# A change to a kernel

A Trainium2 kernel in raw Bass. Each change is traced through the code before it is run; then its result is given, and at the end why.

## The inputs

From the reference program:

~~~python
kernel_name = 'mk_flamingo_gated_d1_seqx_r4_a6f72b'
~~~

The reference program's inputs, by name, type and shape:

~~~text
x: float32 [4, 512, 512]
ctx_512: float32 [4, 512, 128]
g_xattn: float32 [1]
g_ffn: float32 [1]
L0_xattn_W_k: float32 [128, 128]
L0_xattn_b_k: float32 [128]
L0_xattn_ln_gamma: float32 [512]
L0_xattn_ln_beta: float32 [512]
L0_ffn_gate_weight: float32 [8, 512]
L0_ffn_w_gate: float32 [8, 352, 512]
L0_ffn_w_up: float32 [8, 352, 512]
L0_ffn_w_down: float32 [8, 512, 352]
L0_ffn_sw_gate: float32 [704, 512]
L0_ffn_sw_up: float32 [704, 512]
L0_ffn_sw_down: float32 [512, 704]
~~~

## The kernel

This version passes the check below. Parts that the changes do not touch are left out, as marked.

~~~python
import concourse.bass as bass
from concourse import mybir
from contextlib import ExitStack
B, I, H = 4, 512, 512
DC = 128
E, F, TOPK = 8, 352, 2
P = 128
T = B * I
NTILE = T // P
NPAIR = NTILE // 2
HC = H // P
FC = -(-F // P)
FP = FC * P
GATE, UP, DOWN = 0, HC * F, 2 * HC * F
UNIT = DOWN + FC * H
QUARTERS = 4
CHUNK = UNIT // QUARTERS
SHARED_UNITS = 2
SHARED_CHUNKS, EXPERT_CHUNKS = SHARED_UNITS * QUARTERS, E * QUARTERS
NCHUNK = SHARED_CHUNKS + EXPERT_CHUNKS
SLOT_TILES = (T * TOPK + E * (P - 1)) // P
AHEAD = 2
TABLE = SLOT_TILES + AHEAD
META_ROWS = E * T + 10 * P
LN_EPS, SIM_EPS = 1e-5, 1e-6
WSCALE = 256.0
def flamingo_block(nc, x, xT, ctxT, wkT, bk, gates, gamma, beta, gwT, wsrc, out):
    fp32, fp16 = mybir.dt.float32, mybir.dt.float16
    i32, u32 = mybir.dt.int32, mybir.dt.uint32
    ALU, ACT, AX = mybir.AluOpType, mybir.ActivationFunctionType, mybir.AxisListType
    ds = bass.ds
    x1_d = nc.dram_tensor("x1_d", (T, H), fp32, kind="Internal").ap()
    hid_d = nc.dram_tensor("hid_d", (T + P, 2 * H), fp16, kind="Internal").ap()
    meta_d = nc.dram_tensor("meta_d", (META_ROWS, 2), i32, kind="Internal").ap()
    def by_tile(ap):
        return ap[0:T, :].rearrange("(n p) d -> n p d", p=P)
    x_pairs = x.rearrange("(n t p) d -> n p t d", t=2, p=P)
    x1_tiles, hid_tiles, out_tiles = by_tile(x1_d), by_tile(hid_d), by_tile(out)
    ctx = ExitStack()
    with ctx:
        def sb(name, shape, dt):
            return ctx.enter_context(nc.sbuf_tensor(name, shape, dt))
        def pb(name, shape, dt):
            return ctx.enter_context(nc.psum_tensor(name, shape, dt))
        def sem(name):
            return ctx.enter_context(nc.semaphore(name))
        ws = sb("ws", [P, SHARED_UNITS, 2, UNIT], fp16)
        wr = sb("wr", [P, E, 2, UNIT], fp16)
        def overlay(expert, offset, words, dt=fp32):
            flat = wr[:, :, :, :].rearrange("p e s n -> p (e s n)")
            at = expert * 2 * UNIT + 2 * offset
            v = flat[:, at:at + 2 * words]
            return v if dt == fp16 else v.bitcast(dt)
        ctx_t = overlay(3, 0, B * I).rearrange("p (b i) -> p b i", b=B)
        x_t = overlay(4, 0, B * HC * I).rearrange("p (b c i) -> p b c i", b=B, c=HC)
        kvc = [overlay(4, B * HC * I, HC * DC).rearrange("p (c d) -> p c d", c=HC),
               overlay(3, B * I + 1312, HC * DC).rearrange("p (c d) -> p c d", c=HC)]
        kvc_t = overlay(6, 0, B * I).rearrange("p (b i) -> p b i", b=B)
        out_t = overlay(6, B * I, B * I).rearrange("p (b i) -> p b i", b=B)
        xb = overlay(6, 2 * B * I, 4 * H).rearrange("p (r t d) -> p r t d", r=2, t=2)
        nb = overlay(6, 2 * B * I + 4 * H, 2 * H).rearrange("p (t d) -> p t d", t=2)
        gamma_b = overlay(6, 2 * B * I + 6 * H, H)
        beta_b = overlay(6, 2 * B * I + 7 * H, H)
        hl0 = overlay(6, 2 * B * I + 8 * H, H, fp16).rearrange("p (s d) -> p s d", s=2)
        stage_s = overlay(1, 0, SHARED_CHUNKS * CHUNK).rearrange("p (c n) -> p c n", c=SHARED_CHUNKS)
        stage = sb("stage", [P, 2, CHUNK], fp32)
        ring = sb("ring", [P, 2, 2, 2, HC, P], fp16)
# ... lines 68 to 87 left out
        tgs = sb("tgs", [P, 1], fp32)
        gw = overlay(3, B * I + 1280, HC * E).rearrange("p (c e) -> p c e", c=HC)
        gwhl = sb("gwhl", [P, 2, HC, E], fp16)
        half_m = sb("half_m", [P, 2], fp32)
# ... lines 92 to 114 left out
        both = sb("both", [P, 2, E], fp16)
        before = sb("before", [P, 3, E], fp16)
# ... lines 117 to 135 left out
        idxg = sb("idxg", [P, 2], i32)
        idxs = sb("idxs", [P, 2], i32)
        cnt = sb("cnt", [1, 2, E], i32)
        tiles = sb("tiles", [1, E], fp32)
        ends = sb("ends", [1, 4, E], fp32)
        iota_s = sb("iota_s", [1, TABLE], fp32)
        tab = sb("tab", [1, 3, TABLE], fp32)
        te = sb("te", [1, TABLE], i32)
        tr = sb("tr", [1, TABLE], i32)
        misc = pb("misc", [P, 512], fp32)
        sim_ps = pb("sim_ps", [P, 2, 512], fp32)
        g_ps = pb("g_ps", [P, 512], fp32)
        u_ps = pb("u_ps", [P, 512], fp32)
        d_ps = pb("d_ps", [P, 512], fp32)
        xt_ps = pb("xt_ps", [P, 2, HC, P], fp16)
        ht_ps = pb("ht_ps", [P, 1024], fp16)
        ht_v = ht_ps[:, 0:2 * FP].rearrange("p (s c n) -> p s c n", s=2, c=FC)
        lg_ps = misc[:, 0:2 * E]
        rk_ps = misc[:, 32:32 + 2 * E]
        tot_ps = misc[:, 64:64 + E]
        prep_ps = [misc, g_ps, u_ps, d_ps]
        past = sim_ps[0:1, 0, 0:TABLE * E].rearrange("p (s e) -> p s e", e=E)
        past_end = sim_ps[0:1, 1, 0:TABLE * E].rearrange("p (s e) -> p s e", e=E)
        d_wk, d_bk, d_gates, d_gb, d_gw = sem("d_wk"), sem("d_bk"), sem("d_gates"), sem("d_gb"), sem("d_gw")
        d_ctx = [sem(f"d_ctx{b}") for b in range(B)]
        d_ws = [sem(f"d_ws{i}") for i in range(SHARED_CHUNKS // 2)]
        d_xt = [sem(f"d_xt{b}") for b in range(B)]
        d_x = [sem(f"d_x{r}") for r in range(2)]
        d_st = [sem(f"d_st{r}") for r in range(2)]
        d_x1w = [sem(f"d_x1w{t}") for t in range(2)]
        d_x1r = [sem(f"d_x1r{t}") for t in range(2)]
        d_hid = [sem(f"d_hid{t}") for t in range(2)]
        d_out = [sem(f"d_out{t}") for t in range(2)]
        d_fill, d_slots, d_add = sem("d_fill"), sem("d_slots"), sem("d_add")
        d_meta = [sem(f"d_meta{r}") for r in range(2)]
        d_gath = [sem(f"d_gath{r}") for r in range(2)]
        p_kv, p_kt, p_ot, p_sim = sem("p_kv"), sem("p_kt"), sem("p_ot"), sem("p_sim")
        p_xt, p_lg, p_rk = sem("p_xt"), sem("p_lg"), sem("p_rk")
        p_g, p_u, p_ht, p_d = sem("p_g"), sem("p_u"), sem("p_ht"), sem("p_d")
        a_kv, a_kc, a_ot, a_tg, a_os = sem("a_kv"), sem("a_kc"), sem("a_ot"), sem("a_tg"), sem("a_os")
        a_th, a_hi, a_exp, a_h, a_hx = sem("a_th"), sem("a_hi"), sem("a_exp"), sem("a_h"), sem("a_hx")
        a_es, a_cs, a_ch, a_wh = sem("a_es"), sem("a_cs"), sem("a_ch"), sem("a_wh")
# ... lines 178 to 186 left out
        def pair_steps(eng, step):
            step(1, 1)
            step(2, 0)
            with eng.Fori(1, NPAIR // 2 - 1) as k:
                step(2 * k + 1, 1)
                step(2 * k + 2, 0)
            step(NPAIR - 1, 1)
        def first_unit(n):
            return 4 * (n - 1) - 1
        def places(n):
            return range(1, 4) if isinstance(n, int) and n == 1 else range(4)
        def slot_steps(eng, step):
            for s in range(3):
                step(s, s % 2)
            with eng.Fori(1, SLOT_TILES // 2) as k:
                step(2 * k + 1, 1)
                step(2 * k + 2, 0)
            step(SLOT_TILES, 1)
        UNITS_SHARED = NTILE * SHARED_UNITS
        @block.sync
        def _(sp):
            def load(to, what, signal):
                sp.dma_start(to, what).then_inc(signal, 16)
            load(wk_sb, wkT, d_wk)
            load(ctx_t[:, 0, :], ctxT[:, 0, :], d_ctx[0])
            load(bk_sb[:, :], bk, d_bk)
            load(x_t[:, 0, :, :], xT[0], d_xt[0])
            load(ctx_t[:, 1, :], ctxT[:, 1, :], d_ctx[1])
            load(xb[:, 0, :, :], x_pairs[0], d_x[0])
            load(ctx_t[:, 2, :], ctxT[:, 2, :], d_ctx[2])
            load(ctx_t[:, 3, :], ctxT[:, 3, :], d_ctx[3])
            load(g_sb[:, :], gates.partition_broadcast(P), d_gates)
            load(gamma_b, gamma.partition_broadcast(P), d_gb)
            load(beta_b, beta.partition_broadcast(P), d_gb)
            for i in range(SHARED_CHUNKS // 2):
                if i > 0:
                    load(x_t[:, i, :, :], xT[i], d_xt[i])
                load(stage_s[:, 2 * i:2 * i + 2, :], wsrc[2 * i:2 * i + 2].rearrange("c p n -> p c n"), d_ws[i])
            load(xb[:, 1, :, :], x_pairs[1], d_x[1])
            load(gw[:, :, :], gwT, d_gw)
            sp.wait_ge(v_const, 1)
            sp.dma_start(meta_d.rearrange("(p c) k -> p (c k)", p=P),
                         fill.rearrange("p c k -> p (c k)")).then_inc(d_fill, 16)
            sp.dma_start(hid_d[T:T + P, :], zero.bitcast(fp16)).then_inc(d_fill, 16)
            sp.dma_start(out[T:T + P, :], zero).then_inc(d_fill, 16)
            def store_x1(n):
                for t in range(2):
                    sp.wait_ge(v_x1, 2 * n + t + 1)
                    sp.dma_start(x1_tiles[ds(2 * n + t, 1)].rearrange("a p d -> p (a d)"), nb[:, t, :])\
                      .then_inc(d_x1w[t], 16)
            def store_tokens(n):
                for t in range(2):
                    sp.wait_ge(g_lx, 2 * n + t + 1)
                    sp.dma_start(hid_tiles[ds(2 * n + t, 1)].rearrange("a p d -> p (a d)"),
                                 hl[t].rearrange("p s d -> p (s d)")).then_inc(d_hid[t], 16)
            def load_x1(m, t):
                if not (isinstance(m, int) and m == 0):
                    sp.wait_ge(d_out[t], 16 * m)
                    sp.sem_inc(sp_held, 1)
                sp.wait_ge(d_x1w[t], 16 * (m + 1))
                sp.dma_start(yb[:, t, :], x1_tiles[ds(2 * m + t, 1)].rearrange("a p d -> p (a d)"))\
                  .then_inc(d_x1r[t], 16)
            def store_out(m, t):
                sp.wait_ge(v_y, 2 * m + t + 1)
                sp.dma_start(out_tiles[ds(2 * m + t, 1)].rearrange("a p d -> p (a d)"), yb[:, t, :])\
                  .then_inc(d_out[t], 16)
            def step(n, r):
                if not (isinstance(n, int) and n == NPAIR - 1):
                    sp.wait_ge(g_lx, 2 * n)
                    sp.dma_start(xb[:, 1 - r, :, :], x_pairs[ds(n + 1, 1)].rearrange("a p t d -> p (a t) d"))\
                      .then_inc(d_x[1 - r], 16)
                load_x1(n - 1, 0)
                if not (isinstance(n, int) and n == 1):
                    store_out(n - 2, 1)
                load_x1(n - 1, 1)
                store_x1(n)
                store_tokens(n)
                store_out(n - 1, 0)
            def load_meta(s, r):
                if not (isinstance(s, int) and s < 2):
                    sp.wait_ge(d_meta[r], 16 * (s // 2) if isinstance(s, int) else 8 * (s - r))
                row = sp.value_load(tr[0:1, ds(s, 1)], min_val=0, max_val=META_ROWS - P)
                sp.dma_start(meta[:, ds(s, 1), :].rearrange("p a k -> p (a k)"), meta_d[ds(row, P), :])\
                  .then_inc(d_meta[r], 16)
# ... lines 271 to 290 left out
        def _(pool):
# ... lines 292 to 308 left out
            pool.wait_ge(g_const, 11)
            def conv_low(n, u):
                pool.wait_ge(a_ch, 4 * (n - 1) + u + 1)
                w = wr[:, ds(n - 1, 1), :, :].rearrange("p a s n -> p (a s) n")
                c = slice(u * CHUNK, (u + 1) * CHUNK)
                pool.tensor_tensor(w[:, 1, c], stage[:, u % 2, :], w[:, 0, c], ALU.subtract).then_inc(g_cl, 1)
            def low_h(U, p):
                pool.wait_ge(a_hi, U + 1)
                pool.tensor_tensor(act_hl[:, p, 1, 0:F], act_h[:, p, :], act_hl[:, p, 0, 0:F], ALU.subtract)\
                    .then_inc(g_lh, 1)
            def root_sims(n):
                pool.wait_ge(v_q, n + 1)
                pool.tensor_tensor(r1[:, :], q1[:, :], half_m[:, :], ALU.pow).then_inc(g_r, 1)
            def root_x1(n):
                pool.wait_ge(v_q2, n + 1)
                pool.tensor_tensor(r2[:, :], q2[:, :], half_m[:, :], ALU.pow).then_inc(g_r2, 1)
            def low_x(n, r):
                for t in range(2):
                    pool.wait_ge(a_hx, 2 * n + t + 1)
                    pool.tensor_tensor(hl[t][:, 1, :], xb[:, r, t, :], hl[t][:, 0, :], ALU.subtract)\
                        .then_inc(g_lx, 1)
            def scatter(m, t):
                pool.wait_ge(v_mt, m + 1)
                pool.sem_inc(pool_held, 1)
                for c in range(2):
                    pool.indirect_dma_start(
                        out=meta_d, out_offset=bass.IndirectOffsetOnAxis(sli[:, c, t:t + 1], 0),
                        in_=mt[:, t, c, :], in_offset=None).then_inc(d_slots, 16)
            def step(n, r):
                U = first_unit(n)
                later = not (isinstance(n, int) and n == 1)
                if later:
                    low_h(U, 1)
                root_sims(n)
                if later:
                    if isinstance(n, int) and n == 2:
                        pool.wait_ge(d_fill, 48)
                    scatter(n - 2, 0)
                conv_low(n, 0)
                low_h(U + 1, 0)
                if later:
                    scatter(n - 2, 1)
                conv_low(n, 1)
                low_h(U + 2, 1)
                root_x1(n)
                conv_low(n, 2)
                low_h(U + 3, 0)
                low_x(n, r)
                conv_low(n, 3)
            root_sims(0)
            root_x1(0)
            low_x(0, 0)
            pair_steps(pool, step)
            def gather(s, r):
                pool.wait_ge(d_meta[r], 16 * (s // 2 + 1) if isinstance(s, int) else 8 * (s - r) + 16)
                if not (isinstance(s, int) and s < 2):
                    pool.wait_ge(p_xt, NTILE + s - 1)
                pool.tensor_copy(idxg[:, r:r + 1], meta[:, ds(s, 1), 0:1].rearrange("p a k -> p (a k)"))\
                    .then_inc(g_ig, 1)
                pool.wait_ge(g_ig, s + 1)
                pool.sem_inc(pool_held, 1)
                pool.indirect_dma_start(
                    out=gath[:, r, :, :].rearrange("p s d -> p (s d)"), out_offset=None, in_=hid_d,
                    in_offset=bass.IndirectOffsetOnAxis(idxg[:, r:r + 1], 0)).then_inc(d_gath[r], 16)
            U = first_unit(NPAIR)
# ... lines 374 to 387 left out
            def slot_step(s, r):
                if not (isinstance(s, int) and s == SLOT_TILES):
                    gather(s + 2, r)
                    low_h(UNITS_SHARED + s, r)
                if not (isinstance(s, int) and s == 0):
                    pool.tensor_copy(idxs[:, 1 - r:2 - r], meta[:, ds(s - 1, 1), 0:1].rearrange("p a k -> p (a k)"))\
                        .then_inc(g_is, 1)
# ... lines 395 to 407 left out
        def _(act):
            def prep_kv(b):
                if b == 0:
                    act.wait_ge(d_bk, 16)
                act.wait_ge(p_kv, b + 1)
                act.activation(kvc_t[:, b, :], prep_ps[b][:, :], ACT.Identity, bias=bk_sb[:, 0:1],
                               accum_out=ksum[:, b:b + 1]).then_inc(a_kv, 1)
            def prep_kc(b):
                act.wait_ge(p_kt, b + 1)
                if b >= 2:
                    act.wait_ge(p_ot, b - 1)
                act.activation(kvc[b % 2].rearrange("p c d -> p (c d)"), prep_ps[b][:, :], ACT.Copy).then_inc(a_kc, 1)
            def prep_ot(b):
                act.wait_ge(p_ot, b + 1)
                act.activation(out_t[:, b, :], prep_ps[b][:, :], ACT.Copy).then_inc(a_ot, 1)
            def columns(n, r):
                act.wait_ge(a_ot, n // 2 + 1 if isinstance(n, int) else B)
                if not (isinstance(n, int) and n == 0):
                    act.wait_ge(p_sim, 2 * n)
                cols = out_t[:, n // 2, :] if isinstance(n, int) else \
                    out_t[:, ds((n - r) // 2, 1), :].rearrange("p a i -> p (a i)")
                act.activation(outs.rearrange("p t i -> p (t i)"), cols[:, 2 * P * r:2 * P * (r + 1)],
                               ACT.Copy).then_inc(a_os, 1)
            def exp_sims(n):
                act.wait_ge(v_nm, n + 1)
                for t in range(2):
                    act.activation(nb[:, t, :], nb[:, t, :], ACT.Exp, bias=ntop[:, t:t + 1],
                                   accum_out=esum[:, t:t + 1]).then_inc(a_exp, 1)
            def exp_router(m):
                act.wait_ge(v_nl, m + 1)
                for t in range(2):
                    act.activation(es[:, t, :], s8[:, t, :], ACT.Exp, bias=nl[:, t:t + 1], scale=1.0 / WSCALE,
                                   accum_out=ez[:, t:t + 1]).then_inc(a_es, 1)
            def norm(n, r):
                act.wait_ge(v_ln, n + 1)
                for t in range(2):
                    act.activation(xb[:, r, t, :], nb[:, t, :], ACT.Identity, bias=nmr[:, t:t + 1],
                                   scale=r2[:, t:t + 1]).then_inc(a_h, 1)
                    act.wait_ge(a_h, 2 * n + t + 1)
                    if not (isinstance(n, int) and n == 0):
                        act.wait_ge(p_xt, 2 * n - 1 + t)
                        act.wait_ge(d_hid[t], 16 * n)
                    act.activation(hl[t][:, 0, :], xb[:, r, t, :], ACT.Copy).then_inc(a_hx, 1)
            def shared_high(c):
                act.wait_ge(d_ws[c // 2], 16)
                act.activation(ws[:, c // QUARTERS, 0, (c % QUARTERS) * CHUNK:(c % QUARTERS + 1) * CHUNK],
                               stage_s[:, c, :], ACT.Copy, scale=WSCALE).then_inc(a_wh, 1)
            def conv(n, u):
                c = 4 * (n - 1) + u
                act.wait_ge(d_st[u % 2], 16 * (2 * (n - 1) + u // 2 + 1))
                if u == 0 and isinstance(n, int):
                    if n == 2:
                        act.wait_ge(v_wl, SHARED_CHUNKS)
                    if n == NPAIR - 1:
                        act.wait_ge(p_sim, 2 * NPAIR)
                        act.wait_ge(a_os, NPAIR)
                        act.wait_ge(g_lx, 2 * (NPAIR - 1))
                    if n == NPAIR:
                        act.wait_ge(p_xt, NTILE)
                        act.wait_ge(g_lx, NTILE)
                        act.wait_ge(d_hid[0], 16 * NPAIR)
                        for t in range(2):
                            act.wait_ge(d_x1w[t], 16 * NPAIR)
                w = wr[:, ds(n - 1, 1), :, :].rearrange("p a s n -> p (a s) n")
                high = w[:, 0, u * CHUNK:(u + 1) * CHUNK]
                if isinstance(n, int) and n == NPAIR:
                    act.activation(high, stage[:, u % 2, :], ACT.Copy, scale=WSCALE).then_inc(a_ch, 1)
                else:
                    act.activation(stage[:, u % 2, :], stage[:, u % 2, :], ACT.Copy, scale=WSCALE).then_inc(a_cs, 1)
                    act.wait_ge(a_cs, c + 1)
                    act.activation(high, stage[:, u % 2, :], ACT.Copy).then_inc(a_ch, 1)
                if isinstance(n, int) and (c == 0 or c == EXPERT_CHUNKS - 1):
                    return
                if isinstance(n, int) and n == NPAIR and u > 0:
                    act.wait_ge(v_cl, u)
                else:
                    act.wait_ge(g_cl, c)
                act.dma_start(stage[:, (u + 1) % 2, :], wsrc[ds(SHARED_CHUNKS + c + 1, 1)].rearrange("a p n -> p (a n)"))\
                   .then_inc(d_st[(u + 1) % 2], 16)
            def mlp_act(U, p):
                act.wait_ge(p_g, U + 1)
                act.activation(act_h[:, p, :], g_ps[:, 0:F], ACT.Tanh, scale=0.5 / WSCALE).then_inc(a_th, 1)
                act.wait_ge(v_h, U + 1)
                act.activation(act_hl[:, p, 0, 0:F], act_h[:, p, :], ACT.Copy).then_inc(a_hi, 1)
            def step(n, r):
                U = first_unit(n)
                if not (isinstance(n, int) and n == 1):
                    mlp_act(U, 1)
                    conv(n, 0)
                mlp_act(U + 1, 0)
                if isinstance(n, int) and n == 1:
                    prep_ot(B - 1)
                    conv(n, 0)
                exp_sims(n)
                conv(n, 1)
                if not (isinstance(n, int) and n == NPAIR - 1):
                    columns(n + 1, 1 - r)
                mlp_act(U + 2, 1)
                exp_router(n - 1)
                conv(n, 2)
                mlp_act(U + 3, 0)
                norm(n, r)
                conv(n, 3)
            prep_kv(0)
            prep_kv(1)
            prep_kc(0)
            act.wait_ge(d_gates, 16)
            act.activation(tg[:, :], g_sb[:, :], ACT.Tanh).then_inc(a_tg, 1)
            prep_kv(2)
            prep_ot(0)
            columns(0, 0)
            prep_kv(3)
            prep_kc(1)
            shared_high(0)
            prep_ot(1)
            shared_high(1)
            exp_sims(0)
            columns(1, 1)
            prep_kc(2)
            shared_high(2)
            shared_high(3)
            norm(0, 0)
            prep_ot(2)
            prep_kc(3)
            for c in range(4, SHARED_CHUNKS):
                shared_high(c)
            for c in range(2):
                act.dma_start(stage[:, c, :], wsrc[SHARED_CHUNKS + c]).then_inc(d_st[c], 16)
            pair_steps(act, step)
            U = first_unit(NPAIR)
            mlp_act(U, 1)
            conv(NPAIR, 0)
            exp_router(NPAIR - 1)
            mlp_act(U + 1, 0)
            conv(NPAIR, 1)
            mlp_act(U + 2, 1)
            conv(NPAIR, 2)
            mlp_act(U + 3, 0)
            conv(NPAIR, 3)
            mlp_act(U + 4, 1)
            def slot_step(s, r):
                if not (isinstance(s, int) and s == SLOT_TILES):
                    mlp_act(UNITS_SHARED + s, r)
                if isinstance(s, int) and s == 0:
                    act.wait_ge(v_y, NTILE)
                    act.dma_start(out_tiles[NTILE - 1], yb[:, 1, :]).then_inc(d_out[1], 16)
            slot_steps(act, slot_step)
        @block.vector
        def _(dve):
            chain = {"base": 0, "n": 0}
            def tick(ins):
                chain["n"] += 1
                ins.then_inc(v_chain, 1)
            def settle():
                dve.wait_ge(v_chain, chain["base"] + chain["n"])
            def held():
                dve.sem_inc(dve_held, 1)
# ... lines 565 to 573 left out
            dve.tensor_scalar(fill[:, :, 0], filla, float(T), None, ALU.add).then_inc(v_const, 1)
            def center(b):
                dve.wait_ge(a_kv, b + 1)
                tick(dve.tensor_scalar(kmean[:, b:b + 1], ksum[:, b:b + 1], -1.0 / I, None, ALU.mult))
                settle()
                dve.tensor_scalar(kvc_t[:, b, :], kvc_t[:, b, :], kmean[:, b:b + 1], None, ALU.add).then_inc(v_kc, 1)
            def router_weights():
                dve.wait_ge(d_gw, 16)
                tick(dve.tensor_scalar(gwhl[:, 0, :, :], gw[:, :, :], WSCALE, None, ALU.mult))
                settle()
                dve.scalar_tensor_tensor(gwhl[:, 1, :, :].rearrange("p c e -> p (c e)"),
                                         gw[:, :, :].rearrange("p c e -> p (c e)"), WSCALE,
                                         gwhl[:, 0, :, :].rearrange("p c e -> p (c e)"),
                                         ALU.mult, ALU.subtract).then_inc(v_gw, 1)
            def shared_low(c):
                dve.wait_ge(a_wh, c + 1)
                w = ws[:, c // QUARTERS, :, (c % QUARTERS) * CHUNK:(c % QUARTERS + 1) * CHUNK]
                dve.scalar_tensor_tensor(w[:, 1, :], stage_s[:, c, :], WSCALE, w[:, 0, :],
                                         ALU.mult, ALU.subtract).then_inc(v_wl, 1)
            def last_low(u):
                dve.wait_ge(a_ch, EXPERT_CHUNKS - QUARTERS + u + 1)
                w = wr[:, E - 1, :, u * CHUNK:(u + 1) * CHUNK]
                dve.scalar_tensor_tensor(w[:, 1, :], stage[:, u % 2, :], WSCALE, w[:, 0, :],
                                         ALU.mult, ALU.subtract).then_inc(v_cl, 1)
            def mlp_hidden(U, p):
                dve.wait_ge(a_th, U + 1)
                tick(dve.scalar_tensor_tensor(act_h[:, p, :], act_h[:, p, :], 1.0, g_ps[:, 0:F], ALU.add, ALU.mult))
                settle()
                dve.wait_ge(p_u, U + 1)
                dve.scalar_tensor_tensor(act_h[:, p, :], act_h[:, p, :], 0.5 / WSCALE ** 2, u_ps[:, 0:F],
                                         ALU.mult, ALU.mult).then_inc(v_h, 1)
            def hidden_out(U, p):
                dve.wait_ge(p_ht, U + 1)
                dve.tensor_copy(act_t[:, p, :, :, :], ht_v).then_inc(v_ht, 1)
            def shared_out(m, t):
                dve.wait_ge(p_d, 4 * m + 2 * t + 2)
                dve.wait_ge(d_x1r[t], 16 * (m + 1))
                dve.scalar_tensor_tensor(yb[:, t, :], d_ps[:, :], tgs[:, 0:1], yb[:, t, :], ALU.mult, ALU.add)\
                   .then_inc(v_y, 1)
            def tokens_out(m, t, slot):
                dve.wait_ge(p_xt, 2 * m + t + 1)
                dve.tensor_copy(ring[:, slot, t, :, :, :], xt_ps[:, :, :, :]).then_inc(v_xt, 1)
            def attention_stats(n, r):
                dve.wait_ge(d_x[r], 16 * (n // 2 + 1) if isinstance(n, int) else 8 * (n - r) + 16)
                for t in range(2):
                    tick(dve.bn_stats(stx[:, t, :], xb[:, r, t, :]))
                for t in range(2):
                    dve.wait_ge(p_sim, 2 * n + t + 1)
                    tick(dve.bn_stats(sts[:, t, :], sim_ps[:, t, :]))
            def attention_scale():
                settle()
                held()
                for t in range(2):
                    tick(dve.bn_aggr(mvx[:, t, :], stx[:, t, :]))
                    tick(dve.bn_aggr(mvs[:, t, :], sts[:, t, :]))
                settle()
                tick(dve.tensor_scalar(q1a[:, :], mvx[:, :, 1], LN_EPS, SIM_EPS * H, ALU.add, ALU.mult))
                settle()
                dve.tensor_tensor(q1[:, :], q1a[:, :], mvs[:, :, 1], ALU.add).then_inc(v_q, 1)
            def attention_logits(n):
                dve.wait_ge(g_r, n + 1)
                if isinstance(n, int) and n == 0:
                    dve.wait_ge(d_gb, 32)
                for t in range(2):
                    if not (isinstance(n, int) and n == 0):
                        dve.wait_ge(d_x1w[t], 16 * n)
                    dve.scalar_tensor_tensor(nb[:, t, :], sim_ps[:, t, :], r1[:, t:t + 1], gamma_b,
                                             ALU.mult, ALU.mult).then_inc(v_n, 1)
                for t in range(2):
                    dve.wait_ge(v_n, 2 * n + t + 1)
                    held()
                    tick(dve.tensor_tensor_reduce(out=nb[:, t, :], in0=nb[:, t, :], in1=beta_b, scale=1.0,
                                                  scalar=-3.0e38, op0=ALU.add, op1=ALU.max,
                                                  accum_out=top[:, t:t + 1]))
                settle()
                dve.tensor_scalar(ntop[:, :], top[:, :], -1.0, None, ALU.mult).then_inc(v_nm, 1)
            def attention_add(n, r):
                dve.wait_ge(a_exp, 2 * n + 2)
                tick(dve.reciprocal(rsum[:, :], esum[:, :]))
                settle()
                tick(dve.tensor_scalar(coef[:, :], rsum[:, :], tg[:, 0:1], None, ALU.mult))
                settle()
                for t in range(2):
                    dve.scalar_tensor_tensor(nb[:, t, :], nb[:, t, :], coef[:, t:t + 1], xb[:, r, t, :],
                                             ALU.mult, ALU.add).then_inc(v_x1, 1)
                for t in range(2):
                    dve.wait_ge(v_x1, 2 * n + t + 1)
                    tick(dve.bn_stats(st1[:, t, :], nb[:, t, :]))
                settle()
                held()
                for t in range(2):
                    tick(dve.bn_aggr(mv1[:, t, :], st1[:, t, :]))
                settle()
                dve.tensor_scalar(q2[:, :], mv1[:, :, 1], LN_EPS, None, ALU.add).then_inc(v_q2, 1)
            def attention_norm(n):
                dve.wait_ge(g_r2, n + 1)
                dve.scalar_tensor_tensor(nmr[:, :], mv1[:, :, 0], -1.0, r2[:, :], ALU.mult, ALU.mult).then_inc(v_ln, 1)
# ... lines 671 to 694 left out
            def route_place(m):
# ... lines 696 to 710 left out
                settle()
                if not (isinstance(m, int) and m == 0):
                    dve.wait_ge(d_slots, 64 * m)
                tick(dve.tensor_copy(sli[:, :, :], slf[:, :, :]))
# ... lines 715 to 744 left out
                tick(dve.tensor_reduce(tab[:, 1, :], past_end, AX.X, ALU.max))
                settle()
                tick(dve.tensor_scalar(te[:, :], tab[:, 0, :], float(E - 1), None, ALU.min))
                tick(dve.tensor_tensor(tab[:, 2, :], iota_s[:, :], tab[:, 1, :], ALU.subtract))
                settle()
                tick(dve.tensor_scalar(tab[:, 2, :], tab[:, 2, :], float(P), None, ALU.mult))
                settle()
                dve.scalar_tensor_tensor(tr[:, :], tab[:, 0, :], float(T), tab[:, 2, :], ALU.mult, ALU.add)\
                   .then_inc(v_tab, 1)
            def step(n, r):
                U = first_unit(n)
                later = not (isinstance(n, int) and n == 1)
                if later:
                    attention_stats(n, r)
                    hidden_out(U - 1, 0)
                tokens_out(n - 1, 0, 1 - r)
                if later:
                    mlp_hidden(U, 1)
                tokens_out(n - 1, 1, 1 - r)
                if not later:
                    attention_stats(n, r)
                attention_scale()
                if later:
                    hidden_out(U, 1)
                else:
                    for c in range(5, SHARED_CHUNKS):
                        shared_low(c)
                mlp_hidden(U + 1, 0)
                attention_logits(n)
                if later:
                    shared_out(n - 2, 1)
                route_choose(n - 1)
                hidden_out(U + 1, 0)
                mlp_hidden(U + 2, 1)
                attention_add(n, r)
                hidden_out(U + 2, 1)
                mlp_hidden(U + 3, 0)
                attention_norm(n)
                route_place(n - 1)
                shared_out(n - 1, 0)
            center(0)
            center(1)
            center(2)
            attention_stats(0, 0)
            attention_scale()
            center(3)
            attention_logits(0)
            shared_low(0)
            shared_low(1)
            dve.wait_ge(a_tg, 1)
            tick(dve.tensor_scalar(tgs[:, :], tg[:, 1:2], 1.0 / WSCALE, None, ALU.mult))
            attention_add(0, 0)
            shared_low(2)
            attention_norm(0)
            for c in range(3, 5):
                shared_low(c)
            router_weights()
            STEP_TICKS = 43
            step(1, 1)
            step(2, 0)
            before_loop = chain["n"]
            with dve.Fori(1, NPAIR // 2 - 1) as k:
                chain["base"], chain["n"] = before_loop + (k - 1) * (2 * STEP_TICKS), 0
                step(2 * k + 1, 1)
                step(2 * k + 2, 0)
                assert chain["n"] == 2 * STEP_TICKS, chain["n"]
            chain["base"], chain["n"] = 0, before_loop + (NPAIR // 2 - 2) * 2 * STEP_TICKS
            step(NPAIR - 1, 1)
            U = first_unit(NPAIR)
            hidden_out(U - 1, 0)
            tokens_out(NPAIR - 1, 0, 1)
            mlp_hidden(U, 1)
            tokens_out(NPAIR - 1, 1, 1)
            hidden_out(U, 1)
            route_choose(NPAIR - 1)
            last_low(0)
            mlp_hidden(U + 1, 0)
# ... lines 822 to 834 left out
            def slot_tokens_out(s, r):
                dve.wait_ge(p_xt, NTILE + s + 1)
                dve.tensor_copy(xg_t[:, r, :, :, :], xt_ps[:, :, :, :]).then_inc(v_xt, 1)
            def slot_step(s, r):
                U = UNITS_SHARED + s
                hidden_out(U - 1, 1 - r)
                if not (isinstance(s, int) and s == SLOT_TILES):
                    slot_tokens_out(s + 1, 1 - r)
                    mlp_hidden(U, r)
# ... lines 844 to 850 left out
                    dve.wait_ge(d_add, 16 * (s - 2))
                w = meta[:, ds(s - 1, 1), 1:2].rearrange("p a k -> p (a k)").bitcast(fp32)
                dve.tensor_scalar(yb[:, 1 - r, :], d_ps[:, :], w, tgs[:, 0:1], ALU.mult, ALU.mult).then_inc(v_y, 1)
            slot_tokens_out(0, 0)
            head = chain["n"]
            for s in range(3):
                slot_step(s, s % 2)
            assert chain["n"] == head + 3
            with dve.Fori(1, SLOT_TILES // 2) as k:
                chain["base"], chain["n"] = head + 3 + (k - 1) * 2, 0
                slot_step(2 * k + 1, 1)
                slot_step(2 * k + 2, 0)
            chain["base"], chain["n"] = 0, head + 3 + (SLOT_TILES // 2 - 1) * 2
            slot_step(SLOT_TILES, 1)
        @block.tensor
        def _(pe):
            PRODUCTS = ((0, 0), (0, 1), (1, 0))
            UP_FIRST = 1
            def prep_kv(b):
                pe.wait_ge(d_ctx[b], 16)
                pe.matmul(prep_ps[b][:, :], wk_sb, ctx_t[:, b, :], start=True, stop=True).then_inc(p_kv, 1)
            def prep_kc(b):
                pe.wait_ge(v_kc, b + 1)
                for c in range(HC):
                    mm = pe.transpose(prep_ps[b][:, c * P:(c + 1) * P], kvc_t[:, b, c * P:(c + 1) * P], id32)
                mm.then_inc(p_kt, 1)
            def prep_ot(b):
                pe.wait_ge(a_kc, b + 1)
                pe.wait_ge(d_xt[b], 16)
                for c in range(HC):
                    mm = pe.matmul(prep_ps[b][:, :], kvc[b % 2][:, c, :], x_t[:, b, c, :], start=(c == 0), stop=(c == HC - 1))
                mm.then_inc(p_ot, 1)
            def sims(n, r):
                pe.wait_ge(a_os, n + 1)
                kv = kvc_t[:, n // 2, :] if isinstance(n, int) else \
                    kvc_t[:, ds((n - r) // 2, 1), :].rearrange("p a i -> p (a i)")
                for t in range(2):
                    if not (isinstance(n, int) and n == 0):
                        pe.wait_ge(v_n, 2 * n - 1 + t)
                    pe.matmul(sim_ps[:, t, :], outs[:, t, :], kv, start=True, stop=True).then_inc(p_sim, 1)
            def transpose_tokens(src):
                for h in range(2):
                    for c in range(HC):
                        mm = pe.transpose(xt_ps[:, h, c, :], src[:, h, c * P:(c + 1) * P], id16[:, :])
                mm.then_inc(p_xt, 1)
            def pair_tokens(m, t):
                pe.wait_ge(g_lx, 2 * m + t + 1)
                if not (isinstance(m, int) and m == 0 and t == 0):
                    pe.wait_ge(v_xt, 2 * m + t)
                transpose_tokens(hl[t])
            def router_logits(m, slot):
                pe.wait_ge(v_xt, 2 * m + 2)
                if isinstance(m, int) and m == 0:
                    pe.wait_ge(v_gw, 1)
                else:
                    pe.wait_ge(v_rk, m)
                for t in range(2):
                    for c in range(HC):
                        for i, (a, b) in enumerate(PRODUCTS):
                            mm = pe.matmul(lg_ps[:, t * E:(t + 1) * E], ring[:, slot, t, a, c, :], gwhl[:, b, c, :],
                                           start=(c == 0 and i == 0), stop=(c == HC - 1 and i == 2))
                mm.then_inc(p_lg, 1)
            def router_ranks(m):
                pe.wait_ge(v_m, m + 1)
                pe.matmul(rk_ps, below[:, :], both[:, :, :].rearrange("p t e -> p (t e)"), start=True, stop=False)
                mm = pe.matmul(rk_ps, ones[:, :], before[:, 0:2, :].rearrange("p t e -> p (t e)"), start=False, stop=True)
                if isinstance(m, int) and m == NPAIR - 1:
                    mm = pe.matmul(tot_ps, ones[:, :], before[:, 2, :], start=True, stop=True)
                mm.then_inc(p_rk, 1)
            def up_or_gate(ps, at, xs, w, chunks=range(HC)):
                for c in chunks:
                    for i, (a, b) in enumerate(PRODUCTS):
                        mm = pe.matmul(ps[:, 0:F], xs[:, a, c, :], w[:, b, at + c * F:at + (c + 1) * F],
                                       start=(c == 0 and i == 0), stop=(c == HC - 1 and i == 2))
                return mm
            def gate(xs, w):
                up_or_gate(g_ps, GATE, xs, w).then_inc(p_g, 1)
            def up_first(xs, w):
                up_or_gate(u_ps, UP, xs, w, range(UP_FIRST))
            def up_rest(xs, w):
                up_or_gate(u_ps, UP, xs, w, range(UP_FIRST, HC)).then_inc(p_u, 1)
            def transpose_hidden(U, p):
                pe.wait_ge(g_lh, U + 1)
                for h in range(2):
                    for c in range(FC):
                        mm = pe.transpose(ht_v[:, h, c, :], act_hl[:, p, h, c * P:(c + 1) * P], id16[:, :])
                mm.then_inc(p_ht, 1)
            def down(U, p, w, first, last):
                pe.wait_ge(v_ht, U + 1)
                for c in range(FC):
                    for i, (a, b) in enumerate(PRODUCTS):
                        mm = pe.matmul(d_ps[:, :], act_t[:, p, a, c, :], w[:, b, DOWN + c * H:DOWN + (c + 1) * H],
                                       start=(first and c == 0 and i == 0), stop=(last and c == FC - 1 and i == 2))
                mm.then_inc(p_d, 1)
            def unit(n, r, j, between=None, after=None):
                U, p = first_unit(n) + j, (j + 1) % 2
                xs = ring[:, r, 1, :, :, :] if j == 0 else ring[:, 1 - r, j // 3, :, :, :]
                w, w_before = ws[:, p, :, :], ws[:, 1 - p, :, :]
                if j in (1, 3):
                    pe.wait_ge(v_xt, 2 * (n - 1) + j // 3 + 1)
                if isinstance(n, int) and n == 1 and j < 3:
                    pe.wait_ge(v_wl, j * QUARTERS)
                    pe.wait_ge(a_ot, 2 + j)
                piped = not (isinstance(n, int) and n == 1 and j == 1)
                if piped:
                    pe.wait_ge(v_h, U)
                gate(xs, w)
                up_first(xs, w)
                if piped:
                    transpose_hidden(U - 1, 1 - p)
                if between:
                    between()
                up_rest(xs, w)
                if after:
                    after()
                if piped:
                    if p == 1 and not (isinstance(n, int) and n == 1):
                        pe.wait_ge(v_y, 2 * n - 3 + j // 2)
                    down(U - 1, 1 - p, w_before, p == 1, p == 0)
            def step(n, r):
                m = n - 1
                if isinstance(n, int) and n == 1:
                    pair_tokens(0, 0)
                    pair_tokens(0, 1)
                else:
                    unit(n, r, 0, lambda: pair_tokens(m, 0), lambda: pair_tokens(m, 1))
                unit(n, r, 1)
                if isinstance(n, int) and n == 1:
                    prep_ot(B - 1)
                router_logits(m, 1 - r)
                unit(n, r, 2)
                router_ranks(m)
                unit(n, r, 3)
                if not (isinstance(n, int) and n == NPAIR - 1):
                    sims(n + 1, 1 - r)
            pe.wait_ge(g_const, 11)
            pe.wait_ge(d_wk, 16)
            prep_kv(0)
            prep_kv(1)
            prep_kc(0)
            prep_kv(2)
            prep_ot(0)
            prep_kv(3)
            sims(0, 0)
            prep_kc(1)
            prep_ot(1)
            prep_kc(2)
            prep_ot(2)
            sims(1, 1)
            prep_kc(3)
            pair_steps(pe, step)
            def expert(s):
                e = pe.value_load(te[0:1, ds(s, 1)], min_val=0, max_val=E - 1)
                return wr[:, ds(e, 1), :, :].rearrange("p a s n -> p (a s) n")
            def slot_tokens(s, r):
                pe.wait_ge(d_gath[r], 16 * (s // 2 + 1) if isinstance(s, int) else 8 * (s - r) + 16)
                pe.wait_ge(v_xt, NTILE + s)
                transpose_tokens(gath[:, r, :, :])
            unit(NPAIR, 0, 0, lambda: pair_tokens(NPAIR - 1, 0), lambda: pair_tokens(NPAIR - 1, 1))
            router_logits(NPAIR - 1, 1)
            unit(NPAIR, 0, 1)
            router_ranks(NPAIR - 1)
            unit(NPAIR, 0, 2)
            unit(NPAIR, 0, 3)
            unit(NPAIR + 1, 1, 0, None, lambda: slot_tokens(0, 0))
            pe.wait_ge(v_tab, 1)
            pe.wait_ge(g_cl, EXPERT_CHUNKS - QUARTERS)
            pe.wait_ge(v_cl, QUARTERS)
            def slot_step(s, r):
                U = UNITS_SHARED + s
                last, first = isinstance(s, int) and s == SLOT_TILES, isinstance(s, int) and s == 0
                if not last:
                    w = expert(s)
                    pe.wait_ge(v_xt, NTILE + s + 1)
# ... lines 1025 to 1027 left out
                transpose_hidden(U - 1, 1 - r)
                if not last:
                    slot_tokens(s + 1, 1 - r)
                    up_rest(xg_t[:, r, :, :, :], w)
# ... lines 1032 to 1038 left out
_OUTS = [((T + P, H), "float32")]
def kernel(**inputs):
# ... lines 1041 to 1044 left out
    def unit(gate, up, down):
        parts = [m.T.reshape(HC, P, F).transpose(1, 0, 2).reshape(P, HC * F) for m in (gate, up)]
        d = np.zeros((FP, H), down.dtype)
        d[0:F] = down.T
        parts.append(d.reshape(FC, P, H).transpose(1, 0, 2).reshape(P, FC * H))
        return np.concatenate(parts, axis=1)
# ... lines 1051 to 1054 left out
    arrays = {
        "x": a["x"].reshape(T, H),
        "xT": a["x"].transpose(0, 2, 1).reshape(B, HC, P, I).transpose(0, 2, 1, 3),
        "ctxT": a["ctx_512"].transpose(2, 0, 1),
        "wkT": a["L0_xattn_W_k"].T,
        "bk": a["L0_xattn_b_k"].reshape(DC, 1),
        "gates": np.concatenate([a["g_xattn"], a["g_ffn"]]),
        "gamma": a["L0_xattn_ln_gamma"],
        "beta": a["L0_xattn_ln_beta"],
        "gwT": a["L0_ffn_gate_weight"].T.reshape(HC, P, E).transpose(1, 0, 2),
        "wsrc": wsrc,
    }
    nc = bacc.Bacc("TRN2", target_bir_lowering=False, num_devices=1)
    args = []
    for name in arrays:
        arrays[name] = np.ascontiguousarray(arrays[name])
        args.append(nc.dram_tensor(name, arrays[name].shape, mybir.dt.from_np(arrays[name].dtype),
                                   kind="ExternalInput").ap())
    shape, dtype = _OUTS[0]
    args.append(nc.dram_tensor("out", shape, mybir.dt.from_np(np.dtype(dtype)), kind="ExternalOutput").ap())
# ... lines 1075 to 1078 left out
~~~

## The check

Each version is built for the chip and then run in the instruction-level simulator with its race detector on. The run must end, and the outputs must be finite and agree with the reference within bounds. A version can fail by a data race, a semaphore race, a deadlock, NaN or inf, wrong values, a read of memory that it has not written, or a refusal by the build. The simulator fills memory that was never written with NaN and refuses most reads of bytes that still belong to an earlier tile.

## Change 1, to the kernel above

~~~diff
--- before.py
+++ after.py
@@ -153,7 +153,7 @@
         lg_ps = misc[:, 0:2 * E]
         rk_ps = misc[:, 32:32 + 2 * E]
         tot_ps = misc[:, 64:64 + E]
-        prep_ps = [misc, g_ps, u_ps, d_ps]
+        prep_ps = [misc, g_ps, misc, d_ps]
         past = sim_ps[0:1, 0, 0:TABLE * E].rearrange("p (s e) -> p s e", e=E)
         past_end = sim_ps[0:1, 1, 0:TABLE * E].rearrange("p (s e) -> p s e", e=E)
         d_wk, d_bk, d_gates, d_gb, d_gw = sem("d_wk"), sem("d_bk"), sem("d_gates"), sem("d_gb"), sem("d_gw")
@@ -211,19 +211,21 @@
             load(ctx_t[:, 0, :], ctxT[:, 0, :], d_ctx[0])
             load(bk_sb[:, :], bk, d_bk)
             load(x_t[:, 0, :, :], xT[0], d_xt[0])
+            load(xb[:, 0, :, :], x_pairs[0], d_x[0])
             load(ctx_t[:, 1, :], ctxT[:, 1, :], d_ctx[1])
-            load(xb[:, 0, :, :], x_pairs[0], d_x[0])
-            load(ctx_t[:, 2, :], ctxT[:, 2, :], d_ctx[2])
-            load(ctx_t[:, 3, :], ctxT[:, 3, :], d_ctx[3])
             load(g_sb[:, :], gates.partition_broadcast(P), d_gates)
             load(gamma_b, gamma.partition_broadcast(P), d_gb)
             load(beta_b, beta.partition_broadcast(P), d_gb)
             for i in range(SHARED_CHUNKS // 2):
-                if i > 0:
-                    load(x_t[:, i, :, :], xT[i], d_xt[i])
+                if i == 2:
+                    load(x_t[:, 1, :, :], xT[1], d_xt[1])
+                    load(ctx_t[:, 2, :], ctxT[:, 2, :], d_ctx[2])
                 load(stage_s[:, 2 * i:2 * i + 2, :], wsrc[2 * i:2 * i + 2].rearrange("c p n -> p c n"), d_ws[i])
+            load(gw[:, :, :], gwT, d_gw)
             load(xb[:, 1, :, :], x_pairs[1], d_x[1])
-            load(gw[:, :, :], gwT, d_gw)
+            load(ctx_t[:, 3, :], ctxT[:, 3, :], d_ctx[3])
+            load(x_t[:, 2, :, :], xT[2], d_xt[2])
+            load(x_t[:, 3, :, :], xT[3], d_xt[3])
             sp.wait_ge(v_const, 1)
             sp.dma_start(meta_d.rearrange("(p c) k -> p (c k)", p=P),
                          fill.rearrange("p c k -> p (c k)")).then_inc(d_fill, 16)
@@ -344,8 +346,11 @@
                     if isinstance(n, int) and n == 2:
                         pool.wait_ge(d_fill, 48)
                     scatter(n - 2, 0)
-                conv_low(n, 0)
+                if later:
+                    conv_low(n, 0)
                 low_h(U + 1, 0)
+                if not later:
+                    conv_low(n, 0)
                 if later:
                     scatter(n - 2, 1)
                 conv_low(n, 1)
@@ -496,9 +501,11 @@
                     conv(n, 0)
                 mlp_act(U + 1, 0)
                 if isinstance(n, int) and n == 1:
-                    prep_ot(B - 1)
+                    prep_ot(2)
+                exp_sims(n)
+                if isinstance(n, int) and n == 1:
+                    prep_ot(3)
                     conv(n, 0)
-                exp_sims(n)
                 conv(n, 1)
                 if not (isinstance(n, int) and n == NPAIR - 1):
                     columns(n + 1, 1 - r)
@@ -513,24 +520,22 @@
             prep_kc(0)
             act.wait_ge(d_gates, 16)
             act.activation(tg[:, :], g_sb[:, :], ACT.Tanh).then_inc(a_tg, 1)
-            prep_kv(2)
             prep_ot(0)
             columns(0, 0)
-            prep_kv(3)
             prep_kc(1)
-            shared_high(0)
-            prep_ot(1)
-            shared_high(1)
+            for c in range(4):
+                shared_high(c)
             exp_sims(0)
             columns(1, 1)
+            prep_ot(1)
+            prep_kv(2)
+            for c in range(4, 7):
+                shared_high(c)
+            norm(0, 0)
+            shared_high(7)
             prep_kc(2)
-            shared_high(2)
-            shared_high(3)
-            norm(0, 0)
-            prep_ot(2)
+            prep_kv(3)
             prep_kc(3)
-            for c in range(4, SHARED_CHUNKS):
-                shared_high(c)
             for c in range(2):
                 act.dma_start(stage[:, c, :], wsrc[SHARED_CHUNKS + c]).then_inc(d_st[c], 16)
             pair_steps(act, step)
@@ -762,13 +767,15 @@
                     mlp_hidden(U, 1)
                 tokens_out(n - 1, 1, 1 - r)
                 if not later:
+                    shared_low(6)
+                    center(3)
                     attention_stats(n, r)
                 attention_scale()
                 if later:
                     hidden_out(U, 1)
                 else:
-                    for c in range(5, SHARED_CHUNKS):
-                        shared_low(c)
+                    shared_low(7)
+                    router_weights()
                 mlp_hidden(U + 1, 0)
                 attention_logits(n)
                 if later:
@@ -784,10 +791,8 @@
                 shared_out(n - 1, 0)
             center(0)
             center(1)
-            center(2)
             attention_stats(0, 0)
             attention_scale()
-            center(3)
             attention_logits(0)
             shared_low(0)
             shared_low(1)
@@ -796,9 +801,9 @@
             attention_add(0, 0)
             shared_low(2)
             attention_norm(0)
-            for c in range(3, 5):
+            center(2)
+            for c in range(3, 6):
                 shared_low(c)
-            router_weights()
             STEP_TICKS = 43
             step(1, 1)
             step(2, 0)
@@ -868,6 +873,8 @@
             UP_FIRST = 1
             def prep_kv(b):
                 pe.wait_ge(d_ctx[b], 16)
+                if b == 2:
+                    pe.wait_ge(a_ot, 1)
                 pe.matmul(prep_ps[b][:, :], wk_sb, ctx_t[:, b, :], start=True, stop=True).then_inc(p_kv, 1)
             def prep_kc(b):
                 pe.wait_ge(v_kc, b + 1)
@@ -902,6 +909,7 @@
                 pe.wait_ge(v_xt, 2 * m + 2)
                 if isinstance(m, int) and m == 0:
                     pe.wait_ge(v_gw, 1)
+                    pe.wait_ge(a_ot, 3)
                 else:
                     pe.wait_ge(v_rk, m)
                 for t in range(2):
@@ -950,7 +958,7 @@
                     pe.wait_ge(v_xt, 2 * (n - 1) + j // 3 + 1)
                 if isinstance(n, int) and n == 1 and j < 3:
                     pe.wait_ge(v_wl, j * QUARTERS)
-                    pe.wait_ge(a_ot, 2 + j)
+                    pe.wait_ge(a_ot, 2 * j)
                 piped = not (isinstance(n, int) and n == 1 and j == 1)
                 if piped:
                     pe.wait_ge(v_h, U)
@@ -972,11 +980,13 @@
                 if isinstance(n, int) and n == 1:
                     pair_tokens(0, 0)
                     pair_tokens(0, 1)
+                    prep_kc(3)
                 else:
                     unit(n, r, 0, lambda: pair_tokens(m, 0), lambda: pair_tokens(m, 1))
                 unit(n, r, 1)
                 if isinstance(n, int) and n == 1:
-                    prep_ot(B - 1)
+                    prep_ot(2)
+                    prep_ot(3)
                 router_logits(m, 1 - r)
                 unit(n, r, 2)
                 router_ranks(m)
@@ -988,16 +998,14 @@
             prep_kv(0)
             prep_kv(1)
             prep_kc(0)
+            prep_ot(0)
+            prep_kc(1)
+            sims(0, 0)
+            prep_ot(1)
             prep_kv(2)
-            prep_ot(0)
+            sims(1, 1)
+            prep_kc(2)
             prep_kv(3)
-            sims(0, 0)
-            prep_kc(1)
-            prep_ot(1)
-            prep_kc(2)
-            prep_ot(2)
-            sims(1, 1)
-            prep_kc(3)
             pair_steps(pe, step)
             def expert(s):
                 e = pe.value_load(te[0:1, ds(s, 1)], min_val=0, max_val=E - 1)
~~~

### Trace

1. Hunks in order.
- `prep_ps = [misc, g_ps, misc, d_ps]`: batch 2 prep moves from `u_ps` to `misc`, the bank of batch 0 and of `lg_ps`/`rk_ps`/`tot_ps`.
- SP loads reordered: `xb`, `ctx_t`, `x_t`, `gw`.
- Pool step 1: `low_h(0, 0)` before `conv_low(1, 0)`.
- ACT step 1: `prep_ot(2)`, `exp_sims(1)`, `prep_ot(3)`, `conv(1, 0)`.
- ACT prologue reordered; `kv2`, `kc2`, `kv3` later.
- DVE step 1 gains `center(3)` and `router_weights()`; the prologue loses `center(3)` and delays `center(2)`.
- PE: `kv2` waits `a_ot` 1; `router_logits(0)` waits `a_ot` 3; unit waits become `2 * j`; order changed; `kc3`, `ot2`, `ot3` sit in step 1.

2. `misc` as a shared bank. PE order: kv0, kv1, kc0, ot0, kc1, sims0, ot1, kv2, sims1, kc2, kv3, then step 1. Does kv2 overwrite a result of batch 0 that ACT still reads? Batch 0's last reader is ACT `prep_ot(0)`, the first increment of `a_ot` (ACT issues ot0, ot1, ot2, ot3). `if b == 2: pe.wait_ge(a_ot, 1)` closes it for bank and data. Within batch 2: ACT `prep_kv(2)` reads, `a_kv` 3 leads to DVE `center(2)`, `v_kc` 3, PE kc2; ACT copies, `a_kc` 3, PE ot2. Each rewrite has its reader before it.

3. Router use of `misc`. `router_logits(0)` follows ot2 and ot3 on PE. Its new wait `a_ot` 3 is reached only by ACT `prep_ot(2)`, whose increment sits on the reading instruction. `router_ranks(0)` comes later on PE, so the bank is clear there too. Stale written-bits do no harm: each logits group begins with `start=True`, and the groups run one after the other.

4. Unit waits. For n=1, j=1: `a_ot` 2, so ot1 has left `g_ps` before `gate` writes it; `u_ps` has no prep user any more. This unit is not piped, so `d_ps` is not written. For j=2: `a_ot` 4, so ot3 has left `d_ps` before `down(0, ...)`. j=0 is not called for n=1, and j=3 inherits on the same queue. Before the change the thresholds were 3 and 4, covering `u_ps` at j=1; the smaller 2 matches the move.

5. PE and ACT prologue walked for deadlock. ACT: kv0, kv1, kc0, tg, ot0, columns(0), kc1, high 0–3, exp_sims(0), columns(1), ot1, kv2, high 4–6, norm(0), high 7, kc2, kv3, kc3.
- ot0 needs PE ot0, which needs `a_kc` 1 and `d_xt[0]`: both earlier.
- PE kc1 needs `v_kc` 2 from `center(1)`, which needs ACT kv1: earlier. ACT kc1 needs PE kc1, before sims0.
- sims0 needs `a_os` 1 from columns(0): earlier on ACT.
- exp_sims(0) needs `v_nm` 1; DVE has center 0 and 1, stats, scale and logits before it, with `p_sim` 2, `g_r` 1, `d_gb` 32 and `d_x[0]` 16. None waits on later ACT work.
- PE ot1 needs `a_kc` 2 and `d_xt[1]`, loaded without waits. Then kv2, then sims1 on `a_os` 2 and `v_n` 1, 2.
- ACT norm(0) needs `v_ln` 1. DVE before it needs only `a_wh` 3, `a_tg`, `a_exp` 2 and `g_r2` 1.
- `center(2)` needs `a_kv` 3, issued by ACT before norm. kc2 on PE follows from it.

6. The circular-looking part: ACT kc3 waits for PE kc3, now behind `pair_tokens(0, 0)` and `pair_tokens(0, 1)`. Those need `g_lx` 2 (Pool `low_x(0, 0)`, fed by ACT norm(0), already passed) and `v_xt` 1 (DVE `tokens_out(0, 0)`). Ahead of that on DVE stand `center(2)` and `shared_low` 3–5, needing `a_wh` 6: high 5 is before norm. Then PE kc3 needs `v_kc` 4: `shared_low(6)` needs `a_wh` 7, and `center(3)` needs `a_kv` 4, from ACT kv3, after kc2 and before kc3. PE kv3 precedes step 1. No cycle.

7. Step 1. PE unit 1 needs `v_wl` 4 and `v_xt` 1. ACT `mlp_act(0, 0)` needs `p_g` 1, then `v_h` 1. DVE before `mlp_hidden(0, 0)`: stats(1) on `p_sim` 4 (sims1, done), scale, `shared_low(7)` on `a_wh` 8 (passed before kc2), `router_weights` on `d_gw`. ot2 and ot3 need `a_kc` 3 and 4, both in the prologue. ACT ot2, then exp_sims(1): `v_nm` 2 needs `g_r` 2, which Pool gives at the head of its step, and `d_x1w` 16 from SP. ACT ot3 then releases unit 2. `router_logits` needs `v_gw` 1 and `a_ot` 3, both free of unit 2. It closes.

8. Pool order. `low_h(0, 0)` needs `a_hi` 1, from ACT's first act of the step; `conv_low(1, 0)` needs `a_ch` 1, after ot3. `conv(1, 1)` waits `g_cl` 1 before it reloads `stage[:, 0]`, and Pool delivers that next. In later steps `if later: conv_low(n, 0)` leaves the old place.

9. `kvc` slots. kc2 overwrites slot 0 behind `p_ot` 1, kc3 slot 1 behind `p_ot` 2; PE gives `p_ot` in order 0, 1, 2, 3. Sims in pairs 2 and 3 read `kvc_t[:, 1, :]`, centred before kc1; pair 4 reads batch 2, centred before kc2; pair 6 reads batch 3, centred before kc3.

10. Overlays. Is `gw` (expert 3) overwritten before the later `router_weights` reads it? `conv(2, 0)`'s `v_wl` 8 no longer lies after `router_weights`. But PE waits `v_gw` 1 in `router_logits(0)` before unit 2, and ACT `mlp_act(1, 1)` waits `p_g` 2, so conv at n=4 is ordered after both reads. `ctx_t`, `kvc` and `x_t`: ACT waited `p_ot` 4 in `prep_ot(3)` before any conv, and the Trainium skill's TensorE page states that matmuls complete in program order, so kv3, kc3 and ot3 are finished. `stage_s` (experts 1 and 2): `v_wl` 8 still follows all eight `shared_low` calls. `wk_sb` and `id32` are placed in left-out lines; their last readers precede ot3 as well.

11. Counts. `v_wl` runs 0–7 in order: 0, 1, 2, then 3–5, 6, 7. `d_ws` is complete by i=3. Loads: `ctx_t` 0–3 and `x_t` 0–3 appear once each. Were the SP loads moved across any wait? `sp.wait_ge(v_const, 1)` still follows them all.

12. DVE ticks. Added ticks of `center(3)` and `router_weights` fall in step 1, before `before_loop = chain["n"]`, so loop bases are read after them; `STEP_TICKS` counts bodies with symbolic n, where `later` holds, so 43 stands. `center` and `router_weights` bring their own `settle()`.

13. Operands keep legal engines: PE writes PSUM, ACT reads `misc` as it did for batch 0, and Pool touches SBUF only. The riskiest new access is kv2 into `misc`, closed by `pe.wait_ge(a_ot, 1)`; next is `lg_ps`, closed by `pe.wait_ge(a_ot, 3)`. No fault was found, so the forecast is that the version should pass, with the left-out overlay lines as the residual doubt.

Verdict before the run: it passes the check (chance of passing: 90 in 100).

### Result

The version passed the check.

## Why change 1 passed

A near version failed with a data race:

~~~text
PsumBankConflict: PSUM bank conflict (core 0): Activation READ(misc) and the earlier PE WRITE(misc) both use PSUM bank 0, partitions 0-31, and nothing orders them: the earlier instruction is PE instruction #91 and engine Activation is only synchronized with PE instructions through #76.
Prior Instruction I-2901 :  PE Matmult out=[dt.float32@misc_set:[[512, 128], [1, 8]]] in=[dt.float16@gwhl_set+56:[[64, 128], [1, 8]], dt.float16@ring_set+384:[[4096, 128], [1, 128]]] start_tensor_calc=False stop_tensor_calc=False tile_size=(128, 128) tile_position=(0, 0) 
[cut]
~~~

From that version to this one:

~~~diff
--- before.py
+++ after.py
@@ -874,4 +874,6 @@
             def prep_kv(b):
                 pe.wait_ge(d_ctx[b], 16)
+                if b == 2:
+                    pe.wait_ge(a_ot, 1)
                 pe.matmul(prep_ps[b][:, :], wk_sb, ctx_t[:, b, :], start=True, stop=True).then_inc(p_kv, 1)
             def prep_kc(b):
@@ -908,4 +910,5 @@
                 if isinstance(m, int) and m == 0:
                     pe.wait_ge(v_gw, 1)
+                    pe.wait_ge(a_ot, 3)
                 else:
                     pe.wait_ge(v_rk, m)
~~~

The change moves batch 2's preparation into `misc`, the bank that also holds `lg_ps`. On PE, `router_logits(0)` directly follows `prep_ot(2)` and `prep_ot(3)`, while ACT's `prep_ot(2)` still has to copy batch 2's product out of `misc`. `pe.wait_ge(a_ot, 3)` holds the logits until that copy is done, since ACT issues `prep_ot` 0, 1, 2, 3.

The near version lacks this wait. Its earlier `a_ot` 2 covers only batches 0 and 1, and `v_gw` 1 depends on ACT work that precedes `prep_ot(2)`. The message fits exactly: `gwhl_set+56` with `ring_set+384` is b=1, a=0, c=3, the eleventh logits matmul. Counting back from #91, ten earlier logits and four of `prep_ot(3)` leave #76 as the last of `prep_ot(2)`, which ACT had waited for. ACT's `prep_ot(2)` waits `p_ot` 3, which #76 raises, and no other ACT read of `misc` comes between it and `prep_ot(3)`, so the Activation read is `prep_ot(2)`.

The added `a_ot` 1 before `prep_kv(2)` is not what this message is about. `sims(0, 0)` already waits `a_os` 1, and `columns(0, 0)` waits `a_ot` 1 first.

The rule is in the message, and the Trainium skill's PSUM page agrees: two engines must be kept apart by bank and quadrant. The logits could also overwrite data not yet copied; the chip outcome is not run.

The trace in hindsight. The forecast was right. Step 3 decided it: it found that `a_ot` 3 comes from the instruction that reads `misc`, before the logits are written. Step 13 is false where it says "The riskiest new access is kv2 into `misc`, closed by `pe.wait_ge(a_ot, 1)`". That access was already ordered by `sims(0, 0)` on `a_os` 1, which follows `a_ot` 1 through `columns(0, 0)`; the riskiest is `lg_ps`, which step 13 put second. Step 10 rested on left-out lines for the placement of `wk_sb` and `id32`, and the pass settles that doubt for the checker only.

To carry over. When a PSUM bank gains a second use, check for every later writer, including slices such as `lg_ps` under another name, that a wait on the last reader's own semaphore, or a wait that implies it, stands before it; then see which added waits other waits already imply.
